# A change to a kernel

A Trainium2 kernel in raw Bass. Each change is traced through the code before it is run; then its result is given, and at the end why.

## The inputs

From the reference program:

~~~python
kernel_name = 'mk_perceiver_d1_seqx_r4_887c45'
~~~

The reference program's inputs, by name, type and shape:

~~~text
x: float32 [16, 64, 1024]
ctx_1024: float32 [16, 1601, 256]
mask_SxS2_ff0: float32 [64, 1601]
L0_attn_w_gate: float32 [2752, 1024]
L0_attn_w_up: float32 [2752, 1024]
L0_attn_w_down: float32 [1024, 2752]
L0_ffn_router_w: float32 [8, 1024]
L0_ffn_router_b: float32 [8]
L0_ffn_A: float32 [8, 16, 1024]
L0_ffn_Bm: float32 [8, 1024, 16]
~~~

## The kernel

This version passes the check below. Parts that the changes do not touch are left out, as marked.

~~~python
from contextlib import ExitStack
import numpy as np
import concourse.bass as bass
import concourse.mybir as mybir
F32 = mybir.dt.float32
F32R = mybir.dt.float32r
BF16 = mybir.dt.bfloat16
I32 = mybir.dt.int32
ALU = mybir.AluOpType
ACT = mybir.ActivationFunctionType
AX = mybir.AxisListType
B, S, D = 16, 64, 1024
T, HD = 1601, 32
NH, NG = 32, 8
I = 2752
# ... lines 16 to 18 left out
P = 128
# ... lines 20 to 25 left out
TC = (T + P - 1) // P
TLAST = T - (TC - 1) * P
HALF_G = NG // 2
# ... lines 29 to 31 left out
IC = (I + P - 1) // P
ILAST = I - (IC - 1) * P
# ... lines 34 to 45 left out
    def sb(name, shape, dt):
        return ctx.enter_context(nc.sbuf_tensor(f"{phase}_{name}", shape, dt))
    def ps(name, shape):
        return ctx.enter_context(nc.psum_tensor(f"{phase}_{name}", shape, F32))
    def sem(name):
        sems.append(nc.alloc_semaphore(f"{phase}_{name}"))
        return sems[-1]
    return sb, ps, sem
class LayerNorm:
    def __init__(self, nc, ctx, name):
        sem = places(nc, ctx, name)[2]
# ... lines 57 to 64 left out
    def vector(self, dve, x, out, n, gain, out_ready):
# ... lines 66 to 71 left out
        dve.tensor_scalar(self.mv[:, 1:2], self.mv[:, 1:2], EPS, None, ALU.add).then_inc(self.var_ready, 1)
# ... lines 73 to 81 left out
def query_stacks(nc, x, ctx_nat, qstack, q_norms, k_norms):
    with ExitStack() as ctx:
        sb, ps, sem = places(nc, ctx, "queries")
        xt = sb("xt", [P, 2, D], F32)
        q = sb("q", [P, 2, D], F32)
        q3 = sb("q3", [P, 2, NH, 3, HD], F32)
        stack = sb("stack", [3 * HD, 2, 2, NH, S], F32R)
        eye = sb("eye", [P, P], F32)
        BLK = NH // 4
        bank = [ps(f"qT{i}", [P, 512]) for i in range(BLK)]
        ln = LayerNorm(nc, ctx, "ln1")
        KSLOTS = 4
        kn = sb("kn", [P, KSLOTS, TC, NG, HD], F32)
# ... lines 95 to 151 left out
        def _(dve):
            dve.memset(k_norms[:, :, :, :], 0.0).then_inc(k_cleared, 1)
            dve.wait_ge(k_cleared, 1)
            def sum_keys(b):
                dve.wait_ge(k_squared, b + 1)
                dve.tensor_reduce(k_norms[:, b, 0:TC - 1, :], kn[:, b % KSLOTS, 0:TC - 1], AX.X, ALU.add)
                dve.tensor_reduce(k_norms[0:TLAST, b, TC - 1, :], kn[0:TLAST, b % KSLOTS, TC - 1], AX.X, ALU.add
                                  ).then_inc(k_summed, 1)
            def queries(t):
# ... lines 161 to 164 left out
                ln.vector(dve, xt[:, j, :], q[:, j, :], t, HD ** -0.5, q_ready)
# ... lines 166 to 168 left out
                for r in range(3):
                    last = dve.tensor_copy(q3[:, j, :, r, :], q[:, j, :].rearrange("p (h d) -> p h d", d=HD))
# ... lines 171 to 174 left out
                dve.tensor_reduce(q_norms[:, t * NH:(t + 1) * NH], q[:, j, :].rearrange("p (h d) -> p h d", d=HD),
                                  AX.X, ALU.add).then_inc(normed, 1)
            queries(0)
            for t in range(TILES):
                if t + 1 < TILES:
                    queries(t + 1)
                for n in range(BLK):
                    dve.wait_ge(hi_done, t * BLK + n + 1)
                    lo = stack[2 * HD:, t % 2, :, 4 * n:4 * n + 4, :]
                    src = bank[n][2 * HD:3 * HD, :].rearrange("p (h b s) -> p b h s", b=2, s=S)
# ... lines 185 to 193 left out
        def _(act):
            ln.scalar(act, 0)
            for t in range(TILES):
# ... lines 197 to 201 left out
                for n in range(BLK):
                    act.wait_ge(turned, t * BLK + n + 1)
                    src = bank[n][0:3 * HD, :].rearrange("p (h b s) -> p b h s", b=2, s=S)
                    for b in range(2):
                        last = act.copy(stack[:, j, b, 4 * n:4 * n + 4, :], src[:, b])
                    last.then_inc(hi_done, 1)
        @block.tensor
        def _(pe):
            pe.wait_ge(eye_ready, 2)
            for t in range(TILES):
                pe.wait_ge(q3_ready, t + 1)
                for n in range(BLK):
                    if t >= 1:
                        pe.wait_ge(lo_done, (t - 1) * BLK + n + 1)
                    for k in range(4):
                        last = pe.transpose(bank[n][0:3 * HD, k * P:(k + 1) * P],
                                            q3[:, t % 2, 4 * n + k].rearrange("p r d -> p (r d)"), eye[:, :])
                    last.then_inc(turned, 1)
def attention(nc, x, ctx_nat, ctx_t, mask, qstack, shifts, x1):
    with ExitStack() as ctx:
        sb, ps, sem = places(nc, ctx, "attn")
        SPLIT = 3 * HD
        ROWS = SPLIT + 2
        TE = T + T % 2
        kraw = sb("kraw", [P, 2, T], F32)
        khi = sb("khi", [P, T], F32R)
        klo = sb("klo", [P, T], F32R)
        kstack = sb("kstack", [ROWS, 2, HALF_G, TE], F32R)
        qs = sb("qs", [ROWS, 2, HALF_Q], F32R)
        vraw = sb("vraw", [P, 2, TC, HALF_G * HD], F32)
        vaug = sb("vaug", [P, 2, TC, HALF_G, HD + 1], F32)
# ... lines 233 to 239 left out
        probs = sb("probs", [P, 2, 512], F32)
        o_sb = sb("o_sb", [HD + 1, 2, 256], F32)
# ... lines 242 to 245 left out
        ones = sb("ones", [P, T], F32)
        row_scores = ps("row_scores", [P, 2048])
        scores = ps("scores", [P, 2, 512])
        o_acc = ps("o_acc", [P, 512])
# ... lines 250 to 256 left out
        kraw_full = [sem(f"kraw_full{u}") for u in range(2)]
        vraw_full = [sem(f"vraw_full{u}") for u in range(2)]
        stack_full = [[sem(f"stack_full{u}{p}") for p in range(2)] for u in range(2)]
# ... lines 260 to 262 left out
        khi_done = sem("khi_done")
# ... lines 264 to 271 left out
        exp_done = sem("exp_done")
        pv_done = sem("pv_done")
# ... lines 274 to 281 left out
        STACK = 7 * 16
        MAX_AT = {2 * m: m for m in range(8)}
        SHIFT_AT, TURN_AT = 17, 15
        rows = lambda c: P if c < TC - 1 else TLAST
        start_at_one = (x_added, pv_done, x1_stored, o_turned, exp_done, o_copied, o_normed)
        block = ctx.enter_context(nc.Block())
        def load_kraw(sp, b, u):
            sp.dma_start(kraw[:, u, :], ctx_t[bass.ds(b * 2 + u, 1)].rearrange("o p t -> (o p) t")
                         ).then_inc(kraw_full[u], 16)
        def load_vraw(sp, b, u):
            v = ctx_nat[bass.ds(b, 1), :, u * P:(u + 1) * P]
            sp.dma_start(vraw[:, u, 0:TC - 1, :],
                         v[:, 0:(TC - 1) * P].rearrange("o (c p) d -> p (o c) d", p=P)).then_inc(vraw_full[u], 16)
            sp.dma_start(vraw[0:TLAST, u, TC - 1, :],
                         v[:, (TC - 1) * P:T].rearrange("o p d -> (o p) d")).then_inc(vraw_full[u], 16)
        def load_stack(sp, b, u, p):
            for g in (2 * p, 2 * p + 1):
                for r, part in enumerate((khi, klo, khi)):
                    sp.dma_start(kstack[r * HD:(r + 1) * HD, u, g, 0:T].bitcast(F32),
                                 part[g * HD:(g + 1) * HD, :].bitcast(F32)).then_inc(stack_full[u][p], 16)
            cols = slice(p * 512, (p + 1) * 512)
            sp.dma_start(qs[0:SPLIT, u, cols].bitcast(F32),
                         qstack[bass.ds(b, 1), :, u * HALF_Q + p * 512:u * HALF_Q + (p + 1) * 512]
                         .rearrange("o p n -> (o p) n")).then_inc(stack_full[u][p], 16)
# ... lines 306 to 312 left out
        def _(sp):
# ... lines 314 to 320 left out
            for u in range(2):
                sp.wait_ge(khi_done, u + 1)
# ... lines 323 to 326 left out
            def unit(b, u, last):
# ... lines 328 to 336 left out
                if not last:
                    sp.wait_ge(khi_done, n + 3)
                    sp.wait_ge(klo_done, n + 3)
                    sp.wait_ge(pv_done, n * STEPS + TC + 1)
# ... lines 341 to 343 left out
                if not last:
                    sp.wait_ge(pv_done, n * STEPS + STEPS + 1)
# ... lines 346 to 356 left out
        def _(pool):
            identity(pool, eye[:, :], eye_ready)
            pool.memset(pickf[:, :], 0.0).then_inc(const_ready, 1)
            pool.memset(ones[:, :], 1.0).then_inc(const_ready, 1)
# ... lines 361 to 367 left out
            def split_low(n, u):
                pool.wait_ge(khi_done, n + 1)
                pool.tensor_tensor(klo[:, :], kraw[:, u, :], khi[:, :].bitcast(F32),
                                   ALU.subtract).then_inc(klo_done, 1)
            def augment(n, b, u):
                pool.wait_ge(vraw_full[u], (b + 1) * 32)
                pool.sem_inc(past_wait[2])
                vr = vraw[:, u].rearrange("p c (g d) -> p c g d", d=HD)
                for c in range(TC - 1):
                    pool.tensor_copy(vaug[:, u, c, :, 0:HD], vr[:, c])
                pool.tensor_copy(vaug[0:TLAST, u, TC - 1, :, 0:HD], vr[0:TLAST, TC - 1]).then_inc(vaug_done, 1)
            split_low(0, 0)
            augment(0, 0, 0)
            for p in range(2):
                pool.wait_ge(stack_full[0][p], STACK)
            split_low(1, 1)
            def unit(b, u, last):
                n = b * 2 + u
                if not (last and u == 1):
                    b_next = b if u == 0 else b + 1
                    pool.wait_ge(pv_done, n * STEPS + 1)
                    augment(n + 1, b_next, 1 - u)
                if not last:
                    for p in range(2):
                        pool.wait_ge(stack_full[1 - u][p], (b_next + 1) * STACK)
                    split_low(n + 2, u)
# ... lines 394 to 399 left out
        def _(dve):
# ... lines 401 to 404 left out
            for u in range(2):
                for g in range(HALF_G):
                    dve.tensor_copy(kstack[SPLIT:ROWS, u, g, 0:T], ones[SPLIT:ROWS, :]).then_inc(mask_hi, 1)
                dve.tensor_copy(kstack[:, u, :, T:TE], ones[0:ROWS, 0:HALF_G * (TE - T)].unsqueeze(2)).then_inc(mask_hi, 1)
# ... lines 409 to 412 left out
            def round_keys(n, b, u):
                dve.wait_ge(kraw_full[u], (b + 1) * 16)
                dve.tensor_copy(khi[:, :], kraw[:, u, :]).then_inc(khi_done, 1)
            def row_max(n, m):
# ... lines 417 to 420 left out
                dve.tensor_tensor_reduce(junk[:, :], row_scores[:, 0:T], mask2[:, :], 1.0, -FMAX,
                                         ALU.add, ALU.max, maxima[:, m:m + 1]).then_inc(max_done, 1)
# ... lines 423 to 429 left out
            def normalise(n, b, u, p):
                m = n * 2 + p
                o = misc[:, 0:4 * (HD + 1)].rearrange("p (q d) -> p q d", d=HD + 1)
# ... lines 433 to 435 left out
                dve.reciprocal(rden[:, :], o[:, :, HD]).then_inc(rden_ready, 1)
                dve.wait_ge(rden_ready, m + 1)
                out = xo[:, :].rearrange("s (q h d) -> s h q d", h=2, d=HD)
                q0 = 8 * u + 4 * p
                for h in range(2):
                    half = slice(h * S, (h + 1) * S)
                    last = dve.tensor_tensor(out[:, h, q0:q0 + 4, :], o[half, :, 0:HD],
                                             rden[half, :].unsqueeze(2).broadcast_to([S, 4, HD]), ALU.mult)
                last.then_inc(o_normed, 1)
                if u == 1 and p == 1:
                    dve.wait_ge(o_normed, m + 2)
                    dve.wait_ge(xr_full, (b + 1) * 16)
                    dve.tensor_tensor(xo[:, :], xo[:, :], xr[:, :], ALU.add).then_inc(x_added, 1)
            round_keys(0, 0, 0)
            for p in range(2):
                dve.wait_ge(stack_full[0][p], STACK)
            round_keys(1, 0, 1)
# ... lines 453 to 455 left out
            def unit(b, u, last):
# ... lines 457 to 459 left out
                if more:
                    for m in range(8):
                        row_max(n + 1, m)
                        if m == 1 and not last:
                            for p in range(2):
                                dve.wait_ge(stack_full[1 - u][p], (b_next + 1) * STACK)
                            round_keys(n + 2, b + 1, u)
# ... lines 467 to 476 left out
        def _(act):
            def unit(b, u):
                n = b * 2 + u
                for k in range(STEPS):
                    c = k % TC
                    act.wait_ge(scores_ready, n * STEPS + k + 1)
                    if k >= 2:
                        act.wait_ge(pv_done, n * STEPS + k)
                    else:
                        act.wait_ge(pv_done, n * STEPS + 1)
                    act.activation(probs[0:rows(c), k % 2, :], scores[0:rows(c), k % 2, :],
                                   ACT.Exp).then_inc(exp_done, 1)
                    if c == TC - 1:
                        p = k // TC
                        act.wait_ge(pv_done, n * STEPS + k + 2)
                        act.wait_ge(o_turned, n * 2 + p + 1)
                        for j in range(2):
                            last = act.copy(o_sb[:, j, :], o_acc[j * 64:j * 64 + HD + 1, 0:256])
# ... lines 495 to 499 left out
        def _(pe):
# ... lines 501 to 503 left out
            def max_tile(n, b, u, m):
                if m % 4 == 0:
                    pe.wait_ge(stack_full[u][m // 4], (b + 1) * STACK)
# ... lines 507 to 518 left out
            def score(n, b, u, k):
                p, c = k // TC, k % TC
                if k >= 2:
                    pe.wait_ge(exp_done, n * STEPS + k)
                else:
                    pe.wait_ge(exp_done, n * STEPS + 1)
                if k == 0:
                    pe.wait_ge(shift_full[u], (b + 1) * 16)
                t = slice(c * P, c * P + rows(c))
                out = scores[0:rows(c), k % 2, :]
# ... lines 529 to 534 left out
            def weigh(n, u, k):
                p, c = k // TC, k % TC
                pe.wait_ge(exp_done, n * STEPS + k + 2)
# ... lines 538 to 541 left out
                for j in range(2):
                    last = pe.matmul(o_acc[j * 64:j * 64 + HD + 1, 0:256], vaug[0:rows(c), u, c, 2 * p + j, :],
                                     probs[0:rows(c), k % 2, j * 256:(j + 1) * 256],
                                     start=(c == 0), stop=(c == TC - 1))
                last.then_inc(pv_done, 1)
            def turn_output(n, p, maxima_turned):
# ... lines 548 to 551 left out
                for j in range(2):
                    for h in range(2):
                        at = (2 * j + h) * (HD + 1)
                        last = pe.transpose(misc[:, at:at + HD + 1], o_sb[:, j, h * P:(h + 1) * P],
                                            eye[0:HD + 1, 0:HD + 1])
                last.then_inc(o_turned, 1)
            for m in range(8):
                max_tile(0, 0, 0, m)
            turn_maxima(0, 0)
            def unit(b, u, last):
                n = b * 2 + u
                more = not (last and u == 1)
                b_next = b if u == 0 else b + 1
                score(n, b, u, 0)
                for k in range(STEPS):
                    if k + 1 < STEPS:
                        score(n, b, u, k + 1)
                    weigh(n, u, k)
                    if more and k in MAX_AT:
                        max_tile(n + 1, b_next, 1 - u, MAX_AT[k])
                    if k == TURN_AT:
                        turn_output(n, 0, n + 1)
                    if more and k == SHIFT_AT:
                        turn_maxima(n + 1, n * 2 + 1)
                turn_output(n, 1, n + 2 if more else n + 1)
            with pe.Fori(0, B - 1) as b:
                for u in range(2):
                    unit(b, u, False)
            for u in range(2):
                unit(B - 1, u, True)
def score_bound(nc, q_norms, k_norms, mask, bound, bounded):
    with ExitStack() as ctx:
        sb, ps, sem = places(nc, ctx, "bound")
        mk = sb("mk", [P, T], F32)
        most = sb("most", [P, 3], F32)
        all_most = sb("all_most", [P, 3], F32)
        low = sb("low", [P, 1], F32)
        prod = sb("prod", [P, 1], F32)
        ok = sb("ok", [P, 2], F32)
        mk_full = sem("mk_full")
        step = sem("step")
        reduced = sem("reduced")
        prod_ready = sem("prod_ready")
        bound_ready = sem("bound_ready")
        block = ctx.enter_context(nc.Block())
        @block.sync
        def _(sp):
            sp.dma_start(mk[0:S, :], mask).then_inc(mk_full, 16)
        @block.scalar
        def _(act):
            act.wait_ge(prod_ready, 1)
            act.activation(bound, prod[:, :], ACT.Sqrt).then_inc(bound_ready, 1)
        @block.vector
        def _(dve):
            dve.memset(most[:, :], 0.0).then_inc(step, 1)
            dve.wait_ge(step, 1)
            dve.wait_ge(mk_full, 16)
            dve.tensor_reduce(most[:, 1:2], k_norms[:, :, :, :].rearrange("p b c g -> p (b c g)"), AX.X,
                              ALU.max).then_inc(step, 1)
            dve.tensor_reduce(most[:, 0:1], q_norms, AX.X, ALU.max).then_inc(step, 1)
            dve.tensor_reduce(low[0:S, :], mk[0:S, :], AX.X, ALU.max).then_inc(step, 1)
            dve.wait_ge(step, 4)
            dve.scalar_tensor_tensor(most[0:S, 2:3], low[0:S, :], -1.0, low[0:S, :], ALU.mult,
                                     ALU.max).then_inc(step, 1)
            dve.wait_ge(reduced, 1)
            dve.tensor_tensor(prod[:, :], all_most[:, 0:1], all_most[:, 1:2], ALU.mult).then_inc(step, 1)
            dve.tensor_scalar(ok[:, 0:1], all_most[:, 2:3], MASK_MOST, None, ALU.is_le).then_inc(step, 1)
            dve.wait_ge(step, 7)
            dve.scalar_tensor_tensor(bounded, prod[:, :], BOUND_MOST ** 2, ok[:, 0:1], ALU.is_le,
                                     ALU.mult).then_inc(step, 1)
            dve.tensor_scalar(prod[:, :], prod[:, :], 1.001, None, ALU.mult).then_inc(prod_ready, 1)
            dve.wait_ge(bound_ready, 1)
        @block.gpsimd
        def _(pool):
            pool.wait_ge(step, 5)
            pool.partition_all_reduce(all_most[:, :], most[:, :], P, bass.bass_isa.ReduceOp.max).then_inc(reduced, 1)
def attention_bounded(nc, x, ctx_nat, ctx_t, mask, bound, qstack, x1):
    with ExitStack() as ctx:
        sb, ps, sem = places(nc, ctx, "fast")
        SPLIT = 3 * HD
        SLOTS = 2
        RING = 4
        AHEAD = 2
# ... lines 635 to 640 stand in the diff
        kstack = sb("kstack", [SPLIT, 2, HALF_G, T], F32R)
        qs = sb("qs", [SPLIT, 2, HALF_Q], F32R)
        vraw = sb("vraw", [P, 2, TC, HALF_G * HD], F32)
        mask_s = sb("mask_s", [S, T], F32)
        row_most = sb("row_most", [S, 1], F32)
# ... lines 646 to 651 stand in the diff
        xr = sb("xr", [S, D], F32)
        xo = sb("xo", [S, D], F32)
        eye = sb("eye", [P, P], F32)
        scores = ps("scores", [P, SLOTS, WIDE])
        o_acc = ps("o_acc", [P, 2, 512])
        misc = ps("misc", [P, 512])
        ones_ready = sem("ones_ready")
        eye_ready = sem("eye_ready")
        mask_full = sem("mask_full")
        mask_step = sem("mask_step")
        mask_turned = sem("mask_turned")
        mask_copied = sem("mask_copied")
        kraw_full = [sem(f"kraw_full{u}") for u in range(2)]
        vraw_full = [sem(f"vraw_full{u}") for u in range(2)]
        stack_full = [sem(f"stack_full{u}") for u in range(2)]
        xr_full = sem("xr_full")
        khi_done = sem("khi_done")
        klo_done = sem("klo_done")
        scores_ready = sem("scores_ready")
# ... lines 671 to 676 stand in the diff
        o_normed = sem("o_normed")
        x_added = sem("x_added")
        x1_stored = sem("x1_stored")
# ... lines 680 to 686 stand in the diff
            with eng.Fori(1, UNITS // LAP - 1) as lap:
                for j in range(LAP):
                    unit(lap * LAP + j, lap * (LAP // 2) + j // 2, j, looped=True)
            for n in range(UNITS - LAP, UNITS):
                unit(n, n // 2, n % LAP)
        block = ctx.enter_context(nc.Block())
        def load_kraw(sp, b, u):
            sp.dma_start(kraw[:, u, :], ctx_t[bass.ds(b * 2 + u, 1)].rearrange("o p t -> (o p) t")
                         ).then_inc(kraw_full[u], 16)
        def load_vraw(sp, b, u):
            v = ctx_nat[bass.ds(b, 1), :, u * P:(u + 1) * P]
            sp.dma_start(vraw[:, u, 0:TC - 1, :],
                         v[:, 0:(TC - 1) * P].rearrange("o (c p) d -> p (o c) d", p=P)).then_inc(vraw_full[u], 16)
            sp.dma_start(vraw[0:TLAST, u, TC - 1, :],
                         v[:, (TC - 1) * P:T].rearrange("o p d -> (o p) d")).then_inc(vraw_full[u], 16)
        def load_stack(sp, b, u):
            for g in range(HALF_G):
                for r, part in enumerate((khi, klo, khi)):
                    sp.dma_start(kstack[r * HD:(r + 1) * HD, u, g, :].bitcast(F32),
                                 part[g * HD:(g + 1) * HD, :].bitcast(F32)).then_inc(stack_full[u], 16)
            sp.dma_start(qs[0:SPLIT, u, :].bitcast(F32),
                         qstack[bass.ds(b, 1), :, u * HALF_Q:(u + 1) * HALF_Q]
                         .rearrange("o p n -> (o p) n")).then_inc(stack_full[u], 16)
        @block.sync
        def _(sp):
            sp.dma_start(mask_s[:, :], mask).then_inc(mask_full, 16)
            for u in range(2):
                load_kraw(sp, 0, u)
                load_vraw(sp, 0, u)
            for u in range(2):
                sp.wait_ge(khi_done, u + 1)
                sp.wait_ge(klo_done, u + 1)
                load_stack(sp, 0, u)
                if u == 0:
                    load_kraw(sp, 1, 0)
            def store(b):
                sp.wait_ge(x_added, b + 1)
                sp.dma_start(x1[bass.ds(b * S, S), :], xo[:, :]).then_inc(x1_stored, 16)
            def unit(n, b, j, looped=False):
                u = j % 2
                more = looped or n + 2 < UNITS
                if looped or n + 3 < UNITS:
                    sp.wait_ge(klo_done, n + 2)
                    load_kraw(sp, b + 1 if u == 0 else b + 2, 1 - u)
                if u == 0:
                    if looped or n > 0:
                        store(b - 1)
                    sp.dma_start(xr[:, :], x[bass.ds(b * S, S), :]).then_inc(xr_full, 16)
                if more:
                    sp.wait_ge(khi_done, n + 3)
                    sp.wait_ge(klo_done, n + 3)
                    sp.wait_ge(scores_ready, n * TC + TC)
                    load_stack(sp, b + 1, u)
                    sp.wait_ge(pv_done, n * TC + TC)
                    load_vraw(sp, b + 1, u)
            over_units(sp, unit)
            store(B - 1)
            sp.wait_ge(x1_stored, 16 * B)
        @block.gpsimd
        def _(pool):
            identity(pool, eye[:, :], eye_ready)
            pool.memset(ones[:, :], 1.0).then_inc(ones_ready, 1)
            def split_low(n, u):
                pool.wait_ge(khi_done, n + 1)
                pool.tensor_tensor(klo[:, :], kraw[:, u, :], khi[:, :].bitcast(F32),
                                   ALU.subtract).then_inc(klo_done, 1)
            split_low(0, 0)
            pool.wait_ge(stack_full[0], STACK)
# ... lines 755 to 763 stand in the diff
            dve.wait_ge(mask_full, 16)
            dve.tensor_reduce(row_most[:, :], mask_s[:, :], AX.X, ALU.max).then_inc(mask_step, 1)
# ... lines 766 to 777 stand in the diff
                for c in range(c0, c1):
                    last = dve.tensor_copy(mask_t[0:rows(c), c, :], misc[0:rows(c), (c - c0) * S:(c - c0 + 1) * S])
                last.then_inc(mask_copied, 1)
            dve.wait_ge(mask_copied, 4)
            def add_mask(n, j, k, looped):
                g = n * TC + k
                at = j * TC + k
                dve.wait_ge(scores_ready, g + 1)
                if looped or g >= SLOTS:
                    dve.wait_ge(exp_done, g + 1 - SLOTS)
                m = mask_t[0:rows(k), k, :].unsqueeze(1).broadcast_to([rows(k), WIDE // S, S])
                dve.tensor_tensor(masked[0:rows(k), at % SLOTS, :].rearrange("p (h s) -> p h s", s=S),
                                  scores[0:rows(k), at % SLOTS, :].rearrange("p (h s) -> p h s", s=S), m,
                                  ALU.add).then_inc(mask_added, 1)
            def normalise(n, b, u):
                turned = misc[:, :].rearrange("p (w q g d) -> p w q g d", w=2, q=2, g=HALF_G)
                dve.wait_ge(o_turned, n + 1)
                dve.reciprocal(rden[:, :, :], turned[:, 1, :, :, 0]).then_inc(rden_ready, 1)
                dve.wait_ge(rden_ready, n + 1)
                out = xo[:, :].rearrange("s (u g q h d) -> s u h q g d", u=2, g=HALF_G, q=2, h=2)
                for h in range(2):
                    half = slice(h * S, (h + 1) * S)
                    last = dve.tensor_tensor(out[:, u, h], turned[half, 0],
                                             rden[half, :, :].unsqueeze(3).broadcast_to([S, 2, HALF_G, HD]), ALU.mult)
                last.then_inc(o_normed, 1)
                if u == 1:
                    dve.wait_ge(o_normed, n + 1)
                    dve.wait_ge(xr_full, b * 16 + 16)
                    dve.tensor_tensor(xo[:, :], xo[:, :], xr[:, :], ALU.add).then_inc(x_added, 1)
            def unit(n, b, j, looped=False):
# ... lines 808 to 816 stand in the diff
                        normalise(n - 1, b if u == 1 else b - 1, 1 - u)
            over_units(dve, unit)
# ... lines 819 to 826 stand in the diff
            def unit(n, b, j, looped=False):
                for k in range(TC):
                    g = n * TC + k
                    at = j * TC + k
# ... lines 831 to 840 stand in the diff
        def _(pe):
            pe.wait_ge(eye_ready, 2)
            pe.wait_ge(ones_ready, 1)
            pe.wait_ge(mask_step, 2)
            for q in range(4):
                if q >= 1:
                    pe.wait_ge(mask_copied, q)
                for c in range(4 * q, min(4 * q + 4, TC)):
                    last = pe.transpose(misc[0:rows(c), (c % 4) * S:(c % 4 + 1) * S],
                                        mask_s[:, c * P:c * P + rows(c)], eye[0:S, 0:S])
                last.then_inc(mask_turned, 1)
            pe.wait_ge(mask_copied, 4)
            def score(n, b, j, k, looped):
                u, c = j % 2, k
                g = n * TC + k
                at = (j * TC + k) % SLOTS
                if c == 0:
                    pe.wait_ge(stack_full[u], b * STACK + STACK)
                if looped or g >= SLOTS:
                    pe.wait_ge(mask_added, g + 1 - SLOTS)
                t = slice(c * P, c * P + rows(c))
                for q in range(HALF_G):
                    last = pe.matmul(scores[0:rows(c), at, q * 256:(q + 1) * 256], kstack[:, u, q, t],
                                     qs[:, u, q * 256:(q + 1) * 256], start=True, stop=True)
                last.then_inc(scores_ready, 1)
            def weigh(n, b, j, c, looped):
                u = j % 2
                at = (j * TC + c) % RING
                pe.wait_ge(exp_done, n * TC + c + 1)
                if c == 0:
                    pe.wait_ge(vraw_full[u], b * 32 + 32)
# ... lines 872 to 886 stand in the diff
                    pe.wait_ge(o_normed, n)
                pe.sem_inc(past_wait[1])
                for q in range(4):
                    last = pe.transpose(misc[:, q * P:(q + 1) * P], od_sb[:, q * P:(q + 1) * P], eye[:, :])
                last.then_inc(o_turned, 1)
            for k in range(AHEAD):
                score(0, 0, 0, k, False)
            def unit(n, b, j, looped=False):
                for k in range(TC):
                    if k + AHEAD < TC:
                        score(n, b, j, k + AHEAD, looped)
# ... lines 898 to 906 stand in the diff
        sb, ps, sem = places(nc, ctx, "z")
        xt = sb("xt2", [P, TILES, D], F32)
        z = sb("z", [P, 2, D], F32)
        eye = sb("eye", [P, P], F32)
        bank = [ps(f"zT{i}", [P, 4, P]) for i in range(4)]
        ln = LayerNorm(nc, ctx, "ln2")
        eye_ready = sem("eye_ready")
        x_full = [sem(f"x2_full{t}") for t in range(TILES)]
        z_ready = sem("z_ready")
        turned = sem("z_turned")
        hi_done = sem("z_hi_done")
        lo_done = sem("z_lo_done")
        block = ctx.enter_context(nc.Block())
        @block.sync
        def _(sp):
            for t in range(TILES):
                sp.dma_start(xt[:, t, :], x1[t * P:(t + 1) * P, :]).then_inc(x_full[t], 16)
        @block.gpsimd
        def _(pool):
            identity(pool, eye[:, :], eye_ready)
        @block.vector
        def _(dve):
            def normalise(t):
                dve.wait_ge(x_full[t], 16)
                if t >= 2:
                    dve.wait_ge(turned, 2 * (t - 1))
                ln.vector(dve, xt[:, t, :], z[:, t % 2, :], t, 1.0, z_ready)
            normalise(0)
            for t in range(TILES):
                if t + 1 < TILES:
                    normalise(t + 1)
                for h in range(2):
                    dve.wait_ge(hi_done, 2 * t + h + 1)
                    ks, ts = slice(4 * h, 4 * h + 4), slice(t * P, (t + 1) * P)
                    dve.tensor_tensor(z_lo[:, ks, ts], bank[(2 * t + h) % 4][:, :, :], z_hi[:, ks, ts].bitcast(F32),
                                      ALU.subtract).then_inc(lo_done, 1)
        @block.scalar
        def _(act):
            ln.scalar(act, 0)
            for t in range(TILES):
                if t + 1 < TILES:
                    ln.scalar(act, t + 1)
                for h in range(2):
                    act.wait_ge(turned, 2 * t + h + 1)
                    act.copy(z_hi[:, 4 * h:4 * h + 4, t * P:(t + 1) * P],
                             bank[(2 * t + h) % 4][:, :, :]).then_inc(hi_done, 1)
        @block.tensor
        def _(pe):
            pe.wait_ge(eye_ready, 2)
            for t in range(TILES):
                pe.wait_ge(z_ready, t + 1)
                for h in range(2):
                    if t >= 2:
                        pe.wait_ge(lo_done, 2 * t + h - 3)
                    for k in range(4):
                        last = pe.transpose(bank[(2 * t + h) % 4][:, k, :],
                                            z[:, t % 2, (4 * h + k) * P:(4 * h + k + 1) * P], eye[:, :])
                    last.then_inc(turned, 1)
class Search:
    ROUNDS = 32
    STEPS = 7
    def __init__(self, nc, ctx, name, thr, need):
        sb, _, sem = places(nc, ctx, name)
        self.thr, self.need = thr, need
        self.mag = sb("mag", [P, GROUP, I], F32)
        self.below = sb("below", [P, GROUP, I], BF16)
        self.bitf = sb("bitf", [P, GROUP], F32)
        self.bit = sb("bit", [P, GROUP], I32)
        self.cand = sb("cand", [P, GROUP], I32)
        self.taken = sb("taken", [P, GROUP], I32)
        self.fewer = sb("fewer", [P, GROUP], F32)
        self.limit = sb("limit", [P, GROUP], F32)
        self.count = sb("count", [P, GROUP], F32)
        self.upto = sb("upto", [P, GROUP], F32)
        self.short = sb("short", [P, GROUP], F32)
        self.mag_full = [sem(f"mag_full{t}") for t in range(GROUP)]
        self.mag_ready = sem("mag_ready")
        self.cand_ready = sem("cand_ready")
        self.step_done = sem("step_done")
        self.counted = sem("counted")
# ... lines 987 to 1005 left out
    def vector(self, dve):
# ... lines 1007 to 1014 left out
        with dve.Fori(0, self.ROUNDS) as n:
            base = n * self.STEPS + 4
            dve.wait_ge(self.cand_ready, n + 1)
            for t in range(self.MINE):
                last = dve.tensor_scalar(self.below[:, t, :], self.mag[:, t, :], self.cand[:, t:t + 1].bitcast(F32),
                                         None, ALU.is_lt, ALU.add, accum_out=self.count[:, t:t + 1])
# ... lines 1021 to 1037 left out
    def settle(self, dve):
        a, m = slice(0, self.MINE), slice(self.MINE, GROUP)
        dve.wait_ge(self.cand_ready, self.ROUNDS + 1)
        for t in range(self.MINE, GROUP):
            last = dve.tensor_scalar(self.below[:, t - self.MINE, :], self.mag[:, t, :],
                                     self.thr[:, t:t + 1].bitcast(F32), None, ALU.is_le, ALU.add,
                                     accum_out=self.upto[:, t:t + 1])
        last.then_inc(self.settled, 1)
        dve.tensor_scalar(self.need[:, a], self.count[:, a], -1.0, float(KEEP_OUT), ALU.mult,
                          ALU.add).then_inc(self.settled, 1)
# ... lines 1048 to 1051 left out
        dve.tensor_scalar(self.count[:, m], self.count[:, m], float(I), None, ALU.add).then_inc(self.settled, 1)
        dve.tensor_copy(self.taken[:, m], self.short[:, m]).then_inc(self.settled, 1)
        dve.wait_ge(self.settled, 6)
        dve.tensor_tensor(self.thr[:, m], self.thr[:, m], self.taken[:, m], ALU.add).then_inc(self.settled, 1)
# ... lines 1056 to 1059 left out
        dve.tensor_tensor(self.count[:, m], self.count[:, m], self.upto[:, m], ALU.add).then_inc(self.settled, 1)
        dve.wait_ge(self.settled, 10)
        dve.tensor_scalar(self.need[:, m], self.count[:, m], -1.0, float(KEEP_OUT), ALU.mult,
                          ALU.add).then_inc(self.settled, 1)
def project(nc, name, w, z_hi, z_lo, out, search=None):
    with ExitStack() as ctx:
        sb, ps, sem = places(nc, ctx, name)
# ... lines 1067 to 1071 left out
        bank = [ps(f"bank{i}", [P, 512]) for i in range(BANKS)]
# ... lines 1073 to 1150 left out
def kept_rows(nc, group, s_in, u_in, thr, need, h_hi, h_lo):
    with ExitStack() as ctx:
        sb, ps, sem = places(nc, ctx, f"kept{group}")
# ... lines 1154 to 1160 left out
        bank = [ps(f"hT{i}", [P, 4, P]) for i in range(QUADS)]
# ... lines 1162 to 1195 left out
        def _(dve):
            def lows(t):
                for c in range(QUADS):
# ... lines 1199 to 1201 left out
                    for k0, k1, rows in pieces(c):
                        last = dve.tensor_tensor(h_lo[0:rows, k0:k1, out],
                                                 bank[c][0:rows, k0 - 4 * c:k1 - 4 * c, :],
                                                 h_hi[0:rows, k0:k1, out].bitcast(F32), ALU.subtract)
                    last.then_inc(lo_done, 1)
            for t in range(GROUP):
# ... lines 1208 to 1213 left out
                dve.tensor_tensor_scan(rank[:, :], equal[:, :], equal[:, :], 0.0, ALU.add,
# ... lines 1215 to 1219 left out
                dve.scalar_tensor_tensor(equal[:, :], mag[:, t % 2], v, equal[:, :],
                                         ALU.is_gt, ALU.add).then_inc(keep_done, 1)
# ... lines 1222 to 1228 left out
        def _(act):
            for t in range(GROUP + 1):
# ... lines 1231 to 1237 left out
                for c in range(QUADS):
                    n = (t - 1) * QUADS + c
                    act.wait_ge(turned, n + 1)
                    for k0, k1, rows in pieces(c):
                        last = act.copy(h_hi[0:rows, k0:k1, (t - 1) * P:t * P],
                                        bank[c][0:rows, k0 - 4 * c:k1 - 4 * c, :])
# ... lines 1244 to 1257 left out
def down(nc, group, w_down, h_hi, h_lo, x1, x2, search=None):
    with ExitStack() as ctx:
        sb, ps, sem = places(nc, ctx, f"down{group}")
# ... lines 1261 to 1273 left out
        rows = lambda k: P if k < IC - 1 else ILAST
# ... lines 1275 to 1277 left out
        def _(sp):
            r = group * GROUP * P
            for k in range(IC):
                if k >= RAWS:
                    sp.wait_ge(lo_done, k - RAWS + 1)
                sp.dma_start(raw[0:rows(k), k % RAWS, :],
                             w_down[k * P:k * P + rows(k), :]).then_inc(raw_full[k % RAWS], 16)
# ... lines 1285 to 1293 left out
        def round_high(copy, eng, k):
# ... lines 1295 to 1297 left out
            copy(hi[0:rows(k), k % 2, :], raw[0:rows(k), k % RAWS, :]).then_inc(hi_done, 1)
        def take_low(eng, k):
            eng.wait_ge(hi_done, k + 1)
            eng.tensor_tensor(lo[0:rows(k), k % 2, :], raw[0:rows(k), k % RAWS, :],
                              hi[0:rows(k), k % 2, :].bitcast(F32), ALU.subtract).then_inc(lo_done, 1)
# ... lines 1303 to 1309 left out
        def _(act):
# ... lines 1311 to 1314 left out
            else:
                for k in range(IC):
                    round_high(act.copy, act, k)
        @block.vector
        def _(dve):
# ... lines 1320 to 1326 left out
            for t in range(GROUP):
                dve.tensor_tensor(xin[:, t, :], acc[:, t, :], xin[:, t, :], ALU.add).then_inc(added, 1)
        @block.tensor
        def _(pe):
            for k in range(IC):
                pe.wait_ge(lo_done, k + 1)
                for t in range(GROUP):
                    ts = slice(t * P, (t + 1) * P)
                    for a, (hp, wp) in enumerate(((h_hi, hi), (h_hi, lo), (h_lo, hi))):
                        for o in range(0, D, 512):
                            last = pe.matmul(acc[:, t, o:o + 512], hp[0:rows(k), k, ts],
                                             wp[0:rows(k), k % 2, o:o + 512],
                                             start=(k == 0 and a == 0), stop=(k == IC - 1 and a == 2))
                last.then_inc(product_done, 1)
def mixture(nc, x2, router_wt, router_b, a_t, b_t, out):
    with ExitStack() as ctx:
        sb, ps, sem = places(nc, ctx, "mix")
# ... lines 1344 to 1406 left out
        def _(act):
# ... lines 1408 to 1411 left out
            for t in range(TILES):
                if t + 1 < TILES:
                    ln.scalar(act, t + 1)
                for q in range(2):
# ... lines 1416 to 1418 left out
                    act.copy(zt[:, t % 2, 4 * q:4 * q + 4, :], zbank[q][:, :, :]).then_inc(zt_ready, 1)
            act.wait_ge(gate_ready, 1)
            act.activation(gate[:, 1, :], diff[:, :], ACT.Exp).then_inc(exp_ready, 1)
            for t in range(TILES):
# ... lines 1423 to 1425 left out
                act.copy(hwt[:, t % 2, :], tbank[:, (t % 2) * P:(t % 2 + 1) * P]).then_inc(hwt_ready, 1)
        @block.vector
        def _(dve):
# ... lines 1429 to 1435 left out
            for t in range(TILES):
# ... lines 1437 to 1439 left out
                dve.tensor_tensor(left[:, 0, t, :], hbank[:, (t % 2) * 256:(t % 2) * 256 + E], bias[:, :], ALU.add)
# ... lines 1441 to 1443 left out
            for r in range(2):
# ... lines 1445 to 1454 left out
                if r == 0:
                    dve.scalar_tensor_tensor(left[:, 1], first[:, 0], -FMAX, left[:, 0],
                                             ALU.mult, ALU.add).then_inc(step, 1)
# ... lines 1458 to 1460 left out
            dve.tensor_scalar(total[:, :], gate[:, 1, :], 1.0, None, ALU.add).then_inc(step, 1)
# ... lines 1462 to 1469 left out
            dve.tensor_tensor(wts[:, :, :], first[:, 0], first[:, 1], ALU.add).then_inc(step, 1)
# ... lines 1471 to 1479 left out
            for t in range(TILES):
# ... lines 1481 to 1483 left out
                dve.tensor_tensor(xt[:, t, :], obank[:, t % 2, :], xt[:, t, :], ALU.add).then_inc(added, 1)
# ... lines 1485 to 1516 left out
def program(nc, x, ctx_nat, ctx_t, mask, w_gate, w_up, w_down, router_wt, router_b, a_t, b_t, out):
    qstack = nc.dram_tensor("qstack", [B, 3 * HD, NH * S], F32, kind="Internal").ap()
# ... lines 1519 to 1524 left out
        sb = places(nc, ctx, "scores")[0]
# ... lines 1526 to 1579 left out
~~~

## The check

Each version is built for the chip and then run in the instruction-level simulator with its race detector on. The run must end, and the outputs must be finite and agree with the reference within bounds. A version can fail by a data race, a semaphore race, a deadlock, NaN or inf, wrong values, a read of memory that it has not written, or a refusal by the build. The simulator fills memory that was never written with NaN and refuses most reads of bytes that still belong to an earlier tile. The race detector takes semaphore waits and drains, with what follows from them, as order. Queue order serves between TensorE's matmuls and transposes, except in the row-tile case below; on another engine it does not order a compute instruction's write after an earlier compute instruction's read, whatever the distance. It also counts as data races, when nothing orders them, two engines on one PSUM bank and 32-partition quadrant, reads included; two matmuls from different row tiles of one tiling mode into one bank and quadrant; and two Pool instructions in which different Q7 cores both read or both write the same 16 partitions, the cores being counted from each operand's start partition. A wait on an engine's compute instruction covers its earlier compute instructions. Most reads of SBUF or PSUM bytes last written under another tensor's name are refused, padding included.

## Change 1, to the kernel above

~~~diff
--- before.py
+++ after.py
@@ -635,6 +635,8 @@
         UNITS = 2 * B
         LAP = 4
         WIDE = HALF_G * 256
+        PAIRS = TC // 2
+        PAIRS_HELD = 3
         kraw = sb("kraw", [P, 2, T], F32)
         khi = sb("khi", [P, T], F32R)
         klo = sb("klo", [P, T], F32R)
@@ -646,6 +648,7 @@
         mask_t = sb("mask_t", [P, TC, S], F32)
         masked = sb("masked", [P, SLOTS, WIDE], F32)
         probs = sb("probs", [P, RING, WIDE], F32)
+        pair = sb("pair", [P, PAIRS_HELD, WIDE], F32)
         ones = sb("ones", [P, HD], F32)
         od_sb = sb("od_sb", [P, 512], F32)
         rden = sb("rden", [P, 2, HALF_G], F32)
@@ -671,6 +674,8 @@
         mask_added = sem("mask_added")
         exp_done = sem("exp_done")
         pv_done = sem("pv_done")
+        paired = sem("paired")
+        den_done = sem("den_done")
         o_copied = sem("o_copied")
         o_turned = sem("o_turned")
         rden_ready = sem("rden_ready")
@@ -680,7 +685,7 @@
         past_wait = [sem(f"past_wait_{e}") for e in ("vector", "tensor", "gpsimd")]
         STACK = 13 * 16
         rows = lambda c: P if c < TC - 1 else TLAST
-        COPY_AT, TURN_AT, NORM_AT, KEYS_AT = 1, 3, 5, 4
+        COPY_AT, TURN_AT, NORM_AT, KEYS_AT, LOW_AT, LAG = 3, 5, 7, 4, 3, 3
         def over_units(eng, unit):
             for n in range(LAP):
                 unit(n, n // 2, n)
@@ -755,9 +760,16 @@
             split_low(1, 1)
             def unit(n, b, j, looped=False):
                 u = j % 2
-                if looped or n + 2 < UNITS:
-                    pool.wait_ge(stack_full[1 - u], (b + 1 if u == 0 else b + 2) * STACK)
-                    split_low(n + 2, u)
+                for p in range(PAIRS):
+                    if p == LOW_AT and (looped or n + 2 < UNITS):
+                        pool.wait_ge(stack_full[1 - u], (b + 1 if u == 0 else b + 2) * STACK)
+                        split_low(n + 2, u)
+                    pool.wait_ge(exp_done, n * TC + 2 * p + 2)
+                    if looped or n * PAIRS + p >= PAIRS_HELD:
+                        pool.wait_ge(den_done, n * PAIRS + p + 1 - PAIRS_HELD)
+                    at = j * TC + 2 * p
+                    pool.tensor_tensor(pair[:, p % PAIRS_HELD, :], probs[:, at % RING, :],
+                                       probs[:, (at + 1) % RING, :], ALU.add).then_inc(paired, 1)
             over_units(pool, unit)
         @block.vector
         def _(dve):
@@ -766,12 +778,6 @@
             dve.wait_ge(mask_step, 1)
             dve.tensor_scalar(mask_s[:, :], mask_s[:, :], row_most[:, 0:1], bound[0:S, :], ALU.subtract,
                               ALU.subtract).then_inc(mask_step, 1)
-            def round_keys(n, b, u):
-                dve.wait_ge(kraw_full[u], b * 16 + 16)
-                dve.tensor_copy(khi[:, :], kraw[:, u, :]).then_inc(khi_done, 1)
-            round_keys(0, 0, 0)
-            dve.wait_ge(stack_full[0], STACK)
-            round_keys(1, 0, 1)
             for q in range(4):
                 c0, c1 = 4 * q, min(4 * q + 4, TC)
                 dve.wait_ge(mask_turned, q + 1)
@@ -808,9 +814,6 @@
                 u = j % 2
                 for k in range(TC):
                     add_mask(n, j, k, looped)
-                    if k == KEYS_AT and (looped or n + 2 < UNITS):
-                        dve.wait_ge(stack_full[1 - u], (b + 1 if u == 0 else b + 2) * STACK)
-                        round_keys(n + 2, b + 1, u)
                     if k == NORM_AT and (looped or n > 0):
                         if u == 1 and (looped or b > 0):
                             dve.wait_ge(x1_stored, b * 16)
@@ -819,8 +822,15 @@
             normalise(UNITS - 1, B - 1, 1)
         @block.scalar
         def _(act):
+            def round_keys(n, b, u):
+                act.wait_ge(kraw_full[u], b * 16 + 16)
+                act.copy(khi[:, :], kraw[:, u, :]).then_inc(khi_done, 1)
+            round_keys(0, 0, 0)
+            act.wait_ge(stack_full[0], STACK)
+            round_keys(1, 0, 1)
             def copy_output(n, j, looped):
                 act.wait_ge(pv_done, n * TC + TC)
+                act.wait_ge(den_done, n * PAIRS + PAIRS)
                 if looped or n > 0:
                     act.wait_ge(o_turned, n)
                 act.copy(od_sb[:, :], o_acc[:, j % 2, :]).then_inc(o_copied, 1)
@@ -831,10 +841,17 @@
                     act.wait_ge(mask_added, g + 1)
                     if looped or g >= RING:
                         act.wait_ge(pv_done, g + 1 - RING)
+                        if k >= RING:
+                            act.wait_ge(paired, n * PAIRS + (k - RING) // 2 + 1)
+                        else:
+                            act.wait_ge(paired, n * PAIRS - PAIRS + min((k - RING + TC) // 2 + 1, PAIRS))
                     act.activation(probs[0:rows(k), at % RING, :], masked[0:rows(k), at % SLOTS, :],
                                    ACT.Exp).then_inc(exp_done, 1)
                     if k == COPY_AT and (looped or n > 0):
                         copy_output(n - 1, j - 1, looped)
+                    if k == KEYS_AT and (looped or n + 2 < UNITS):
+                        act.wait_ge(stack_full[1 - j % 2], (b + 1 if j % 2 == 0 else b + 2) * STACK)
+                        round_keys(n + 2, b + 1, j % 2)
             over_units(act, unit)
             copy_output(UNITS - 1, 1, True)
         @block.tensor
@@ -872,15 +889,25 @@
                     if looped or n >= 2:
                         pe.wait_ge(o_copied, n - 1)
                 for q in range(HALF_G):
-                    pe.matmul(o_acc[q * HD:(q + 1) * HD, j % 2, 0:256],
-                              vraw[0:rows(c), u, c, q * HD:(q + 1) * HD],
-                              probs[0:rows(c), at, q * 256:(q + 1) * 256],
-                              start=(c == 0), stop=(c == TC - 1), skip_group_check=True)
+                    last = pe.matmul(o_acc[q * HD:(q + 1) * HD, j % 2, 0:256],
+                                     vraw[0:rows(c), u, c, q * HD:(q + 1) * HD],
+                                     probs[0:rows(c), at, q * 256:(q + 1) * 256],
+                                     start=(c == 0), stop=(c == TC - 1), skip_group_check=True)
+                    if q == HALF_G - 1 and c < TC - 1:
+                        last.then_inc(pv_done, 1)
+                if c == TC - 1:
+                    for q in range(HALF_G):
+                        last = pe.matmul(o_acc[q * HD:(q + 1) * HD, j % 2, 256:512], ones[0:rows(c), :],
+                                         probs[0:rows(c), at, q * 256:(q + 1) * 256],
+                                         start=False, stop=False, skip_group_check=True)
+                    last.then_inc(pv_done, 1)
+            def total_up(n, j, p):
+                pe.wait_ge(paired, n * PAIRS + p + 1)
                 for q in range(HALF_G):
-                    last = pe.matmul(o_acc[q * HD:(q + 1) * HD, j % 2, 256:512], ones[0:rows(c), :],
-                                     probs[0:rows(c), at, q * 256:(q + 1) * 256],
-                                     start=False, stop=(c == TC - 1), skip_group_check=True)
-                last.then_inc(pv_done, 1)
+                    last = pe.matmul(o_acc[q * HD:(q + 1) * HD, j % 2, 256:512], ones[:, :],
+                                     pair[:, p % PAIRS_HELD, q * 256:(q + 1) * 256],
+                                     start=False, stop=(p == PAIRS - 1), skip_group_check=True)
+                last.then_inc(den_done, 1)
             def turn_output(n, looped):
                 pe.wait_ge(o_copied, n + 1)
                 if looped or n > 0:
@@ -898,9 +925,16 @@
                     elif looped or n + 1 < UNITS:
                         score(n + 1, b if j % 2 == 0 else b + 1, (j + 1) % LAP, k + AHEAD - TC, looped)
                     weigh(n, b, j, k, looped)
+                    p = (k - LAG) // 2
+                    if (k - LAG) % 2 == 1:
+                        if p >= 0:
+                            total_up(n, j, p)
+                        elif p == -1 and (looped or n > 0):
+                            total_up(n - 1, j - 1, PAIRS - 1)
                     if k == TURN_AT and (looped or n > 0):
                         turn_output(n - 1, looped)
             over_units(pe, unit)
+            total_up(UNITS - 1, 1, PAIRS - 1)
             turn_output(UNITS - 1, True)
 def transposed_split(nc, x1, z_hi, z_lo):
     with ExitStack() as ctx:
~~~

### Trace

1. The diff in order.
 - Constants PAIRS, PAIRS_HELD; new SBUF `pair`; new semaphores `paired`, `den_done`; COPY/TURN/NORM_AT become 3/5/7, and LOW_AT=3, LAG=3 are added.
 - Pool: each unit forms six sums of `probs` slots; `split_low` moves to p=3.
 - DVE: `round_keys` and its waits leave the prologue and the unit.
 - ACT: takes `round_keys` (writes `khi`), gains waits on `paired`, and `copy_output` waits on `den_done`.
 - PE: ones-matmuls run only for chunk 12 in `weigh`; `total_up` adds the paired ones into `o_acc[..., 256:512]`.

2. Shapes. TC=13, TLAST=65, PAIRS=6. Pairs cover chunks 0..11, all 128 rows, so `pair` and `ones[:, :]` at full height read only written rows. Chunk 12 has 65 rows and is handled alone with `rows(c)`. A slot partly written by chunk 12 is rewritten at 128 rows before it is paired: chunk 12 of unit 0 is slot 0, next used by chunk 3 of unit 1 (16 % 4 = 0). Every chunk enters the denominator exactly once.

3. Indices. LAP*TC=52 divides by RING=4, so `at % RING` in Pool agrees with ACT and PE across laps. PAIRS % PAIRS_HELD = 0, so `p % PAIRS_HELD` equals the global index modulo 3, as the wait `n * PAIRS + p + 1 - PAIRS_HELD` assumes.

4. PE schedule. `(k - LAG) % 2 == 1` holds at even k. k=0 gives p=-2, nothing. k=2 gives p=-1, the earlier unit's pair 5. k=4,6,8,10,12 give p=0..4. The last pair of unit 31 is the call after the loop. `j - 1` of -1 gives -1 % 2 = 1 in Python, the right bank.

5. Can ACT overwrite a slot that Pool still reads? For k>=4 the reused chunk is k-4, pair (k-4)//2, and the wait is one more than that. For k=0 the chunk is 9 of the earlier unit, pair 4: min(9//2+1, 6)=5. k=1 and 2 reuse chunks 10 and 11: 6 each. k=3 reuses chunk 12: min(7,6)=6. PE's reads are held by `pv_done, g + 1 - RING`, and chunk 12's increment sits on its last ones-matmul, so both its reads are covered. Ordered.

6. Can Pool overwrite `pair` under PE? Pair 3 of unit 0 waits `den_done` 1, which is `total_up` of pair 0. In a middle unit pair 0 waits 6n-2, pair 3 of the earlier unit, the same slot 0. PE reads after `paired` n*6+p+1, and Pool reads probs after `exp_done` n*13+2p+2. All Pool operands start at partition 0, so each Q7 core keeps its own 16 partitions. Both inputs are fp32 SBUF, legal for Pool.

7. Accumulation bits. `weigh` c=0 has start=True on bank j%2 for each 32-partition quadrant. The Trainium skill's PSUM page says this clears the whole bank in those quadrants, so the first ones-matmul in columns 256:512 must come later and then overwrites. It is `total_up(n, j, 0)` at k=4, after `weigh` k=0. Pairs 1..4 and chunk 12 add. Pair 5 runs at k=2 of the next unit; does that unit's start at k=0 clear its bits? That start goes to the other bank, so no. The next start in this bank, unit n+2, waits `o_copied` n+1, after the copy of unit n.

8. ACT's read of `o_acc` at k=3 of unit n waits pv_done 13n and den_done 6n. PE writes no more to that bank before `o_copied` n. TensorE completes matmuls in order, so the last q's increment covers the other quadrants. No collision.

9. `khi` on ACT. `round_keys(n+2)` waits for `stack_full[1-u]` of unit n+1. Those DMAs were issued after klo_done n+2, hence after Pool read khi for unit n+1, and their completion covers the DMA reads of khi. The counts are b+1 for u=0 and b+2 for u=1, matching the load numbers. kraw is reloaded after klo_done, which follows khi_done. An fp32-to-F32R `act.copy` already occurs in `query_stacks`, and klo is computed from the rounded khi, so the split stays exact.

10. Semaphore reuse. The next DMA on `stack_full[1-u]` is in SP unit n+1 and needs khi_done n+4, which ACT gives only after passing its wait, and klo_done n+4 covers Pool's wait. The next kraw load likewise follows ACT's round. The removed DVE waits guarded only khi and kraw, which DVE no longer touches; `add_mask` keeps its own waits.

11. Deadlock: the ring ACT, Pool, PE, SP.
 - ACT k=10 needs pair 3 of unit n. Pool first does `split_low(n+2)`, which needs ACT's k=4 round and the stack of unit n+1. That stack was issued in SP unit n-1 after klo_done n+2 (Pool unit n-1) and scores_ready 13n (PE unit n-1, k=10). All earlier.
 - SP unit n-1 may sit in `store`, waiting on DVE's normalise at k=7 of unit n-1; that needs PE's k=5 turn, which needs ACT's k=3 copy, which needs `total_up` at PE k=2.
 - PE k=2 has issued score k=4, needing mask_added of chunk 2, and weigh k=2, needing exp of chunk 2. Neither needs ACT past k=3. Pair 5 of the earlier unit needs den_done for pair 2, PE k=8 of that unit.
 - PE k=4 waits pair 0, which needs exp 1 and the earlier unit's pair 3 total, issued at its k=10.
 - Last units: n=30 and 31 skip keys on ACT and Pool alike under `n + 2 < UNITS`. Prologue: ACT rounds 0, waits stack 0, rounds 1; SP loads between. No cycle.

12. od_sb and misc. `copy_output(n-1)` waits o_turned n-1; the turn waits o_copied and, as its printed wait shows, o_normed. DVE at k=7 waits o_turned n. Moving the points from 1/3/5 to 3/5/7 keeps their order.

13. Space. `pair` adds 12288 bytes; the listed tensors of this phase come to about 155860 bytes, well below the usable 208 KiB. PSUM: scores 4 banks, o_acc 2, misc 1, unchanged.

14. Weighing. The riskiest access is ACT's rewrite of a `probs` slot while Pool pairs it across a unit boundary, closed by the `min((k - RING + TC) // 2 + 1, PAIRS)` wait. Next is the late pair 5 total beside the next unit's start, closed by the alternate bank. No fault was found; the forecast is a pass, with residual doubt in the left-out lines.

Verdict before the run: it passes the check (chance of passing: 88 in 100).

### Result

The version passed the check. It also gave the right result on a Trainium2 chip.

## Why change 1 passed

A near version failed with a data race:

~~~text
PsumBankConflict: PSUM bank conflict (core 0): PE WRITE(fast_o_acc) and the earlier Activation READ(fast_o_acc) both use PSUM bank 4, partitions 0-31, and nothing orders them: the earlier instruction is Activation instruction #157 and engine PE is only synchronized with Activation instructions through #156.
Prior Instruction I-2862 : ACT TensorCopy wait:S[fast_den_done]>=6 out=[dt.float32@fast_od_sb_set:[[512, 128], [1, 512]]] in=[dt.float32@fast_o_acc_set:[[1024, 128], [1, 512]]]  update:S[fast_o_copied]++1
[cut]
~~~

From that version to this one:

~~~diff
--- before.py
+++ after.py
@@ -686,5 +686,5 @@
         STACK = 13 * 16
         rows = lambda c: P if c < TC - 1 else TLAST
-        COPY_AT, TURN_AT, NORM_AT, KEYS_AT, LOW_AT, LAG = 2, 4, 6, 4, 3, 3
+        COPY_AT, TURN_AT, NORM_AT, KEYS_AT, LOW_AT, LAG = 3, 5, 7, 4, 3, 3
         def over_units(eng, unit):
             for n in range(LAP):
@@ -930,6 +930,6 @@
                         if p >= 0:
                             total_up(n, j, p)
-                        elif looped or n > 0:
-                            total_up(n - 1, j - 1, p + PAIRS)
+                        elif p == -1 and (looped or n > 0):
+                            total_up(n - 1, j - 1, PAIRS - 1)
                     if k == TURN_AT and (looped or n > 0):
                         turn_output(n - 1, looped)
~~~

The easiest break is the last pair of a unit, totalled in the next unit while ACT prepares to copy that bank. ACT waits `den_done, n * PAIRS + PAIRS`, so each unit must give exactly six increments. `(k - LAG) % 2 == 1` holds at every even k: k=4 to 12 give p=0 to 4, k=2 gives p=-1, and k=0 gives p=-2. The line `elif p == -1 and (looped or n > 0):` lets only k=2 issue the late total, so den_done 6 means that pair 5 of unit 0 has been added.

In the near version the bare `elif looped or n > 0:` also took k=0 and called `total_up` with p+PAIRS=4. Pair 4 of unit 0, already totalled at k=12, was totalled again, and that was the sixth increment. The copy with `wait:S[fast_den_done]>=6` could then read `o_acc` in bank 4 while pair 5 at k=2 still had to write it. The printed part of the message does not name the PE instruction, but pair 5's total at k=2 is the only PE write to unit 0's bank between the sixth increment and PE's next wait on `o_copied`. The other changed line moves the copy from k=2 to k=3. By the code (not run), that alone would not close the race, because the exp of chunk 3 needs only scores that PE issues at k=1, before that total.

The rule comes from the message and from the Trainium skill's PSUM page: two engines on one bank and quadrant need an order. The page says such a collision is a hardware error on trn2. The repeated total would also spoil the denominator (not run).

The trace in hindsight. The forecast was right. Step 4 decided it by enumerating even k, "k=0 gives p=-2, nothing", and step 8 used the resulting six increments, den_done 6n, to order the copy after the last total. Steps 5 and 6 recount correctly: waits of 5, 6, 6, 6 at the unit boundary and 6n-2 for pair 0. The SBUF sum also recounts, to 155864 bytes. The closing step ranked the `probs` reuse first and did not single out the increment count as a risk, though step 4 covers it. Its residual doubt over left-out lines is settled by the pass for the simulator, and by the separate chip result for the run on the chip.

To carry over. When an accumulation's last step is deferred into the next loop unit, list every trip the guard admits, negative indices included, and check that the increments per unit equal the count the reader waits for.
